# A change to a kernel

A Trainium2 kernel in Tile. Each change is traced through the code before it is run; then its result is given, and at the end why.

## The inputs

From the reference program:

~~~python
kernel_name = 'mk_macaron_d1_jaxref_r4_9d5a06'
~~~

The reference program's inputs, by name, type and shape:

~~~text
L0_attn_x: float32 [4, 1024, 256]
L0_attn_lnq_s: float32 [256]
L0_attn_lnq_b: float32 [256]
L0_attn_Wq: float32 [256, 1024]
L0_attn_bq: float32 [1024]
L0_attn_lnk_s: float32 [256]
L0_attn_lnk_b: float32 [256]
L0_attn_Wk: float32 [256, 1024]
L0_attn_bk: float32 [1024]
L0_attn_lnv_s: float32 [256]
L0_attn_lnv_b: float32 [256]
L0_attn_Wv: float32 [256, 1024]
L0_attn_bv: float32 [1024]
L0_attn_Wo: float32 [1024, 256]
L0_attn_bo: float32 [256]
L0_attn_lnm_s: float32 [256]
L0_attn_lnm_b: float32 [256]
L0_attn_W1: float32 [256, 512]
L0_attn_b1: float32 [512]
L0_attn_W2: float32 [512, 256]
L0_attn_b2: float32 [256]
L0_ffn_gate_W: float32 [256, 8]
L0_ffn_W1: float32 [8, 256, 128]
L0_ffn_b1: float32 [8, 128]
L0_ffn_W2: float32 [8, 128, 256]
L0_ffn_b2: float32 [8, 256]
L0_ffn_Ws1: float32 [256, 128]
L0_ffn_bs1: float32 [128]
L0_ffn_Ws2: float32 [128, 256]
L0_ffn_bs2: float32 [256]
L0_ffn_route_scale: float32 []
~~~

## The kernel

This version passes the check below. Parts that the changes do not touch are left out, as marked.

~~~python
import math
import concourse.bass as bass
import concourse.tile as tile
from concourse import mybir, bass_isa
from concourse.masks import make_identity
F32 = mybir.dt.float32
F16 = mybir.dt.float16
I32 = mybir.dt.int32
AF = mybir.ActivationFunctionType
ALU = mybir.AluOpType
AX = mybir.AxisListType
PSUM = bass.MemoryType.PSUM
P = 128
D = 256
S = 1024
NT = S // P
H = 16
HD = 64
NPAIR = H // 2
E = 8
HID = 128
MH = 512
EPS = 1e-5
CX = 4.0
CXA = 0.125
CQK = 2.0
AQK = CXA * CQK
CV = 256.0
AV = CXA * CV
CWO = 32.0
CW1 = 32.0
CG = 16.0
CW2 = 32.0
NOSYNC = mybir.DependencyInfo(mybir.DependencyClass.NoSync, mybir.DependencyReason.DATA)
ORDER = (8, 0, 1, 2, 3, 4, 5, 6, 7)
BC = 0
KEEP = 1
SPL = 1
OD = 4
TQ = 0
BXF = 1
BWQ = 1
QG = 'sync'
QO = 'sync'
JL = 0.3
BX = 2
AHEAD = 1
KW = 8
FILL = 0.75
JOBS = (0.35, 0.35, 0.35, 0.1)
BLD = 2
BU = 3
BGB = 3
BH = 1
BAT = 2
PR = (0, 200, 50)
XP = 1
AP_ = 1
SY = 3
OY = 0
MY = 0
GELU_C = 0.044715
PN = 1
RB = 1
BWO = 1
HACT = (1,)
BPT = 3
BPK = 4
LT = 1
LV = 3
LD = 5
NV = 2
CM = 256.0
class Job:
    def __init__(self, prep, burst, second, after=None, dep=None):
        self.prep, self.burst, self.second = prep, burst, second
        self.after, self.dep, self.done = after, dep, False
class Kernel:
    def __init__(self, tc, a, nb):
        self.tc, self.nc, self.a, self.nb = tc, tc.nc, a, nb
        self.n = 0
        self.fill, self.owed = [], 0.0
        self.jobs, self.job_owed, self.runner, self.idle = [], 0.0, self.run_jobs(), True
        self.behind = None
        self.before, self.since, self.in_gelu = {}, {}, False
        self.held, self.kept = {}, []
        self.paced = []
    def tile(self, pool, shape, dt, tag, **kw):
        self.n += 1
        return pool.tile(shape, dt, tag=tag, name=f"{tag}_{self.n}", **kw)
    def S_(self):
        return self.tile(self.psS, [P, 1024], F32, "S")[:]
    def F_(self):
        return self.tile(self.psF, [P, 512], F32, "F")
    def run(self):
        tc = self.tc
        with tc.tile_pool(name="const", bufs=1) as self.cp, \
             tc.tile_pool(name="main", bufs=1) as self.mp, \
             tc.tile_pool(name="dram", bufs=1, space=bass.MemoryType.DRAM) as self.dp, \
             tc.tile_pool(name="psS", bufs=2, space=PSUM) as self.psS, \
             tc.tile_pool(name="psA", bufs=1, space=PSUM) as self.psA, \
             tc.tile_pool(name="psF", bufs=3, space=PSUM) as self.psF:
            self.x1d = [self.tile(self.dp, [S, D], F32, f"x1d{b}") for b in range(self.nb)]
            self.gd = self.tile(self.dp, [2 * self.nb, E, S], F32, "gd")
            self.av = self.tile(self.psA, [P, 512], F32, "av")
            self.xa, self.h, self.ln1, self.unbiased = {}, {}, {}, []
            with tc.tile_pool(name="setup", bufs=3) as self.sp:
# ... lines 108 to 121 left out
            with tc.tile_pool(name="att", bufs=1) as self.ap:
# ... lines 123 to 125 left out
                self.finish_jobs(self.last)
    def push(self, rank, g):
        at = len(self.fill)
        while at and self.fill[at - 1][0] > rank:
            at -= 1
        self.fill.insert(at, (rank, g))
        return g
    def pump(self, budget, job_budget):
        self.owed += budget
        while self.owed > 0 and self.fill:
            self.step()
        self.owed = min(self.owed, 1.0)
        self.job_owed += job_budget
        while self.job_owed > 0 and not (self.idle and not self.jobs):
            self.job_step()
        self.job_owed = min(self.job_owed, 1.0)
    def step(self):
        item = self.fill[0]
        c = next(item[1], None)
        if c is None:
            self.fill.remove(item)
        else:
            self.owed -= c
    def job_step(self):
        self.job_owed -= next(self.runner)
    def run_jobs(self):
        last = None
        def prep_next():
            if self.jobs and (self.jobs[0].dep is None or self.jobs[0].dep.done):
                next(self.jobs[0].prep, None)
# ... lines 156 to 162 left out
        while True:
# ... lines 164 to 172 left out
            hp = self.tile(self.mp, [P, 2, E + 1, 512], F16, "hp", bufs=BH)
            for c in job.burst(hp):
                yield c
            yield from end()
            for t in range(4):
                for c in job.second(t, hp):
                    for _ in range(max(1, round(c * PN))):
                        prep_next()
                    yield c
            last = job
    def late(self, i, name):
        if name is not None:
            self.tc.add_manual_dep(i.ins, name, NOSYNC, reason="order")
    def tabled(self, out, in_, func, **kw):
        i = self.nc.scalar.activation(out, in_, func, **kw).ins
        gelu = func == AF.Gelu
        if gelu != self.in_gelu:
            self.before, self.since, self.in_gelu = self.since, {}, gelu
        for name in [self.since["last"]] if func != AF.Tanh and "last" in self.since else self.before.values():
            self.tc.add_manual_dep(i, name, NOSYNC, reason="table order")
        self.since[i.name if func == AF.Tanh else "last"] = i.name
    def drain(self, g=None):
        while self.fill and (g is None or any(x[1] is g for x in self.fill)):
            self.step()
    def finish_jobs(self, jobs):
        while not all(j.done for j in jobs):
            self.job_step()
    def finish(self, g):
        for _ in g:
            pass
    def split_w(self, src, scale, col, name, width):
        nc = self.nc
        C = src.shape[1]
        if name is None:
            hi = self.tile(self.sp, [P, C, width], F16, "sph", bufs=2)
            lo = self.tile(self.sp, [P, C, width], F16, "spl", bufs=2)
        else:
            hi = self.cp.tile([P, C, width], F16, tag=name + "h", name=name + "h")
            lo = self.cp.tile([P, C, width], F16, tag=name + "l", name=name + "l")
        eng = nc.gpsimd if C > 1 and width > E and SPL else nc.vector
        def go():
            for c in range(C):
                x = src[:, c, :]
                if col is None and eng is nc.vector:
                    nc.scalar.mul(hi[:, c, :], x, scale)
                    eng.scalar_tensor_tensor(lo[:, c, :], x, scale, hi[:, c, :], ALU.mult, ALU.subtract)
                else:
                    i = (eng.tensor_scalar(x, x, scale, None, ALU.mult) if col is None else
                         eng.tensor_scalar(x, x, col[:, c:c + 1], scale, ALU.mult, ALU.mult))
                    if eng is nc.vector:
                        self.late(i, self.held.get("router"))
                    nc.scalar.copy(hi[:, c, :], x)
                    eng.tensor_tensor(lo[:, c, :], x, hi[:, c, :], ALU.subtract)
                yield 0
        return hi, lo, go()
    def split_to(self, src, scale, col, dram, at):
        C, width = src.shape[1:]
        hi, lo, g = self.split_w(src, scale, col, None, width)
        yield from g
        for i, t in enumerate((hi, lo)):
            self.nc.sync.dma_start(dram[i, :, at:at + C * width].rearrange("p (c n) -> p c n", c=C), t[:])
    def split_now(self, *args):
        hi, lo, g = self.split_w(*args)
        for _ in g:
            pass
        return hi, lo
    def cols(self, ap, n, name):
        t = self.cp.tile([P, n], F32, tag=name, name=name)
        self.nc.sync.dma_start(t[:], ap.rearrange("(c p) -> p c", p=P), allow_slow_non_contiguous=True)
        return t
    def load_w(self, ap, c, width):
        t = self.tile(self.sp, [P, c, width], F32, "wload")
        self.nc.sync.dma_start(t[:], ap.rearrange("(c p) n -> p c n", p=P))
        return t
    def bias_cols(self, w, bcol, scale, base, name):
        nc = self.nc
        n = base.shape[1]
        out = self.cp.tile([P, n], F32, tag=name, name=name)
        ps = self.av[:, :P]
        for i in range(n):
            for kc in range(2):
                m = nc.tensor.matmul(ps[:, i:i + 1], w[:, kc, i * P:(i + 1) * P], bcol[:, kc:kc + 1],
                                     start=(kc == 0), stop=(kc == 1))
                if kc == 0:
                    self.late(m, self.held["gates"])
        nc.vector.tensor_tensor(out[:], ps[:, :n], base[:], ALU.add)
        nc.vector.tensor_scalar(out[:], out[:], scale, None, ALU.mult)
        return out
    def row_bcast(self, ap, n, name):
        t = self.cp.tile([P, n], F32, tag=name, name=name)
        self.nc.sync.dma_start(t[:], ap.rearrange("(o n) -> o n", o=1).broadcast_to([P, n]))
        return t
    def setup_ffn(self):
        nc, a, cp = self.nc, self.a, self.cp
        self.ident = cp.tile([P, P], F32, tag="ident", name="ident")
        make_identity(nc, self.ident[:])
        gw = self.tile(self.sp, [P, 2, E], F32, "gwl", bufs=1)
        nc.sync.dma_start(gw[:], a["gW"].rearrange("(c p) n -> p c n", p=P))
        self.rs = self.row_bcast(a["rs"], 1, "rs")
        self.mhalf = cp.tile([P, 4, 2], F32, tag="mhalf", name="mhalf")
        nc.gpsimd.memset(self.mhalf[:], -0.5)
        wf = self.tile(self.sp, [P, E + 1, 512], F32, "wf", bufs=1)
        for kc in range(2):
# ... lines 276 to 278 left out
        self.b1 = cp.tile([P, E + 1], F32, tag="b1f", name="b1f")
# ... lines 280 to 283 left out
        b2 = self.tile(self.sp, [E + 1, 1, D], F32, "b2f", bufs=1)
# ... lines 285 to 287 left out
        self.rank = cp.tile([P, E, 4], F32, tag="rank", name="rank")
        nc.gpsimd.iota(self.rank[:], [[-1, E], [0, 4]], base=E, channel_multiplier=0,
                       allow_small_or_imprecise_dtypes=True)
        self.gt3 = cp.tile([P, S], F16, tag="gt3", name="gt3")
        self.b23 = cp.tile([P, D], F16, tag="b23", name="b23")
# ... lines 293 to 296 left out
        self.sel = cp.tile([P, E, P], F16, tag="sel", name="sel")
# ... lines 298 to 302 left out
        self.wfs = cp.tile([P, E + 1, 2, 512], F16, tag="wfs", name="wfs")
# ... lines 304 to 313 left out
        b2h = self.b23[:E + 1]
        nc.scalar.mul(b2h, b2[:, 0, :], CW2)
        nc.scalar.mul(self.b23[32:32 + E + 1], b2[:, 0, :], CW2)
        nc.vector.scalar_tensor_tensor(self.b23[64:64 + E + 1], b2[:, 0, :], CW2, b2h, ALU.mult, ALU.subtract)
    def setup_attention(self):
        nc, a, cp = self.nc, self.a, self.cp
        self.mk = cp.tile([P, 2, P], F16, tag="mk", name="mk")
        nc.gpsimd.memset(self.mk[:], 0.0)
        nc.gpsimd.memset(self.mk[0:1, 0, P - 1:P], -999.0)
        nc.gpsimd.memset(self.mk[0:1, 1, 0:1], 1.0)
        self.low = []
        for n, j in enumerate((0, 0, 1)):
            t = cp.tile([P, 2, S], F16, tag=f"low{n}", name=f"low{n}")
            r = 64 - 64 * j
            nc.gpsimd.memset(t[r:r + 64], 0.0)
            if j == 0:
                nc.gpsimd.memset(t[r:r + 1, 1, :], CM)
            nc.sync.dma_start(t[r + 1:r + 2, 1, S - P:], self.mk[0:1, 0, :])
            nc.sync.dma_start(t[r + 1:r + 2, 0, 0:P], self.mk[0:1, 1, :])
            self.low.append(t)
        self.V = []
        for i in range(NV):
            t = cp.tile([P, NT, 2, 129], F16, tag=f"V{i}", name=f"V{i}")
            nc.gpsimd.memset(t[:, :, :, 64:65], 1.0)
            self.V.append(t)
        yield 0
        self.wqd = self.tile(self.dp, [NPAIR, P, 3, 2, 2, P], F16, "wqd")
        self.bqkv = []
# ... lines 342 to 355 left out
        self.wod = self.tile(self.dp, [2, P, 8 * D], F16, "wod")
        w = self.load_w(a["Wo"], 8, D)
        self.bo = self.row_bcast(a["bo"], D, "bo")
        bv = self.tile(self.sp, [P, NPAIR, P], F32, "bvb", bufs=1)
        nc.vector.tensor_copy(bv[:], self.bqkv[2][:].unsqueeze(2).to_broadcast([P, NPAIR, P]))
        ps = self.av[:, :D]
        for c in range(NPAIR):
            nc.tensor.matmul(ps, bv[:, c, :], w[:, c, :], start=(c == 0), stop=(c == NPAIR - 1))
        nc.vector.scalar_tensor_tensor(self.bo[:], ps, 1.0 / AV, self.bo[:], ALU.mult, ALU.add)
        yield from self.split_to(w, CWO, None, self.wod, 0)
        s = self.cols(a["lnm_s"], 2, "lnms")
        bc = self.cols(a["lnm_b"], 2, "lnmb")
        base = self.cols(a["b1"], 4, "b1base")
        w = self.load_w(a["W1"], 2, MH)
        self.mb1 = self.bias_cols(w, bc, 1.0, base, "mb1")
        hi, lo, g = self.split_w(w, CW1, s, "mw1", MH)
        yield from g
        self.mw1 = hi, lo
        w = self.load_w(a["W2"], 4, D)
        hi, lo, g = self.split_w(w, CW2, None, "mw2", D)
        yield from g
        self.mw2 = hi, lo
        self.mb2 = self.row_bcast(a["b2"], D, "mb2")
    def stats(self, x, mv, r, nb, twice=False):
        nc = self.nc
        for t in range(4):
            st = self.tile(self.mp, [P, 6], F32, "bst", bufs=2)
            nc.vector.bn_stats(st[:], x[:, t, :])
            nc.vector.bn_aggr(mv[:, t, :], st[:])
            if t % 2:
                yield 0
        k = 2 if twice else 1
        v = self.tile(self.mp, [P, 4, 2], F32, "var", bufs=2)[:, :, :k]
        c = 1.0 if twice else CX
        nc.gpsimd.tensor_scalar(v[:, :, 0], mv[:, :, 1], EPS, 1.0 / c ** 2, ALU.add, ALU.mult)
        if twice:
            nc.gpsimd.tensor_scalar(v[:, :, 1], mv[:, :, 1], (1.0 + EPS) / CXA ** 2, EPS ** 2 / CXA ** 2,
                                    ALU.mult, ALU.add)
        nc.gpsimd.tensor_tensor(r[:, :, :k], v, self.mhalf[:, :, :k], ALU.pow)
        nb = nb[:, :, :k]
        nc.gpsimd.tensor_tensor(nb, r[:, :, :k], mv[:, :, 0:1].to_broadcast([P, 4, k]), ALU.mult)
        nc.gpsimd.tensor_scalar(nb, nb, -1.0, 0.0, ALU.mult, ALU.add)
        yield 0
    def ln_tiles(self, name, bufs=2):
        return [self.tile(self.mp, [P, 4, 2], F32, name + n, bufs=bufs) for n in ("mv", "r", "nb")]
    def transposed(self, x, r, nb, xt, dma):
        nc = self.nc
        for g in range(0, 4, 2):
            xn = self.tile(self.mp, [P, 2, D], F32, "ld", bufs=BLD)
# ... lines 405 to 407 left out
            if dma:
                st = self.tile(self.mp, [P, 2, 2, D], F16, "xs", bufs=2)
# ... lines 410 to 424 left out
    def half_tile(self):
        return self.tile(self.mp, [P, 4, 4, P], F16, "xF", bufs=BXF)
    def mm(self, *args, start, **kw):
        i = self.nc.tensor.matmul(*args, start=start, **kw).ins
        if start and self.behind is not None:
            self.tc.add_manual_dep(i, self.behind, NOSYNC, reason="pace")
    def mm3(self, out, wh, wl, xh, xl, first=True, last=True):
        mm = self.mm
        mm(out, wh, xh, start=first, stop=False)
        mm(out, wh, xl, start=False, stop=False)
        mm(out, wl, xh, start=False, stop=last)
    def router(self, xt, slot, half, spread):
# ... lines 437 to 439 left out
        ps = self.S_() if spread else self.F_()
# ... lines 441 to 446 left out
        def psum(i, k=E):
            return scratch[:, i:i + k].rearrange("p e t -> p t e")
        def sbuf(tag, k=E):
            return self.tile(wk, [P, k, n], F32, tag)[:].rearrange("p e t -> p t e")
# ... lines 451 to 481 left out
        if not spread:
            gt = self.tile(wk, [E, 512], F32, "ld", bufs=BLD)
        ps = self.S_() if spread else self.F_()
# ... lines 485 to 494 left out
        last = nc.vector.tensor_tensor(self.gt3[32:32 + E, o], gp, self.gt3[:E, o], ALU.subtract)
        self.held.setdefault("router", last.ins.name)
        yield 0
    def ffn(self, x, slot, half, burst, after, dep=None):
# ... lines 499 to 501 left out
        def prep():
            nonlocal xt
            mv, r, nb = self.ln_tiles("f")
            yield from self.stats(x(), mv, r, nb)
            xt = self.half_tile()
            yield from self.transposed(x(), r[:, :, 0], nb[:, :, 0], xt, not spread)
            yield from self.router(xt, slot, half, spread)
        def burst(hp):
            hs = slice(half * 512, half * 512 + 512)
            for i, e in enumerate(ORDER):
                ps = self.F_()
                for kc in range(2):
                    ks = slice(kc * HID, (kc + 1) * HID)
                    self.mm3(ps[:].rearrange("p (t c) -> p t c", t=4), self.wfs[:, e, 0, ks], self.wfs[:, e, 1, ks],
                             xt[:, :, kc, :], xt[:, :, 2 + kc, :], first=(kc == 0), last=(kc == 1))
                u = self.tile(wk, [P, 512], F32, "u", bufs=BU)[:] if spread else ps[:]
                self.tabled(u, ps[:], AF.Gelu, bias=self.b1[:, e:e + 1], scale=1.0 / (CX * CW1))
                if e == E:
                    nc.scalar.mul(hp[:, 0, e], u, CG)
                    nc.vector.scalar_tensor_tensor(hp[:, 1, e], u, CG, hp[:, 0, e], ALU.mult, ALU.subtract)
                    continue
                if spread:
                    if e % 2 == 0:
                        two = self.S_()
                    gb = two[:, e % 2 * 512:e % 2 * 512 + 512]
                    nc.tensor.matmul(gb, self.sel[:, e, :], self.gt3[:, hs], start=True, stop=True)
                else:
                    gb = self.tile(wk, [P, 512], F32, "gb", bufs=BGB)[:]
                    getattr(nc, QG).dma_start(gb, self.gd[slot, e, hs].unsqueeze(0).broadcast_to([P, 512]))
                nc.vector.tensor_tensor(u, u, gb, ALU.mult)
                nc.scalar.copy(hp[:, 0, e], u)
                nc.vector.tensor_tensor(hp[:, 1, e], u, hp[:, 0, e], ALU.subtract)
            yield BC
        def second(t, hp):
            acc = self.F_()[:, :D]
            ts = slice(t * P, (t + 1) * P)
# ... lines 538 to 548 left out
    def half_of(self, a, half):
        return a[half * 512:half * 512 + 512].rearrange("(t p) d -> p t d", p=P)
    def load_x(self, b, half):
        x = self.tile(self.mp, [P, 4, D], F32, "x", bufs=BX)
        getattr(self.nc, QO).dma_start(x[:], self.half_of(self.a["x"][b], half))
        return x
    def front(self, b, xs=None):
        nc = self.nc
        self.ln1[b] = []
        xs = xs or {}
        def job(half):
            def x():
                if half not in xs:
                    xs[half] = self.load_x(b, half)
                return xs[half]
            def after():
                getattr(nc, QO).dma_start(self.half_of(self.x1d[b], half), x()[:])
                ln = self.ln_tiles("a", 6)
                self.ln1[b].append(ln)
                yield from self.stats(x(), *ln, True)
                if b == 0:
                    yield from self.front_ln(b, half, x())
            return self.ffn(x, 2 * b, half, b == 0, after=after)
        return [job(0), job(1)]
    def front_ln(self, b, half, x=None):
        nc, mp = self.nc, self.mp
        if half == 0:
            self.h[b] = self.tile(mp, [P, NT, D], F32, "h", bufs=2)
            self.xa[b] = self.tile(mp, [P, NT, 4, P], F16, "xA")
        hs = slice(half * 4, half * 4 + 4)
        h, xa = self.h[b][:, hs], self.xa[b][:, hs]
        if x is None:
            x = h
            getattr(nc, QO).dma_start(h, self.half_of(self.x1d[b], half))
        _, r, nb = self.ln1[b][half]
        yield from self.transposed(x, r[:, :, 1], nb[:, :, 1], xa, b > 0)
        for t in range(4):
            nc.gpsimd.tensor_scalar(h[:, t, :], x[:, t, :], r[:, t, 0:1], nb[:, t, 0:1], ALU.mult, ALU.add)
        self.unbiased.append(h)
        if b:
            self.add_bo()
        yield 0
    def add_bo(self):
        for h in self.unbiased:
            self.nc.gpsimd.tensor_tensor(h, h, self.bo[:].unsqueeze(1).to_broadcast([P, 4, D]), ALU.add)
        self.unbiased = []
    def project_qk(self, b, p, i):
        nc = self.nc
        xa = self.xa[b]
        if (b, p) not in self.wq:
            self.load_wq(b, p)
        w = self.wq[b, p]
        st = self.tile(self.ap, [P, 2, S], F16, "qk", bufs=3)
        self.staged[b, p, i] = st
        wh, wl, bias = w[:, i, 0], w[:, i, 1], self.bqkv[i]
        hi, lo = st[:, 0], st[:, 1]
        for g in range(2):
            o = slice(g * 512, g * 512 + 512)
            ps = self.F_()
            for kc in range(2):
                self.mm3(ps[:].rearrange("p (t c) -> p t c", t=4), wh[:, kc], wl[:, kc],
                         xa[:, g * 4:g * 4 + 4, kc, :], xa[:, g * 4:g * 4 + 4, 2 + kc, :],
                         first=(kc == 0), last=(kc == 1))
            nc.vector.tensor_scalar(hi[:, o], ps[:], bias[:, p:p + 1], None, ALU.add)
            nc.vector.scalar_tensor_tensor(lo[:, o], ps[:], bias[:, p:p + 1], hi[:, o], ALU.add, ALU.subtract)
            yield 1.3
    def load_wq(self, b, p):
        w = self.tile(self.mp, [P, 3, 2, 2, P], F16, "wq", bufs=BWQ)
        self.nc.sync.dma_start(w[:], self.wqd[p])
        self.wq[b, p] = w
    def stack(self, q, j):
        dma = self.nc.sync.dma_start
        b, p = divmod(q, NPAIR)
        sq, sk = (self.staged[b, p, i] for i in range(2))
        own, other = slice(j * 64, j * 64 + 64), slice(64 - j * 64, 128 - j * 64)
        AC = self.tile(self.ap, [P, 2, S], F16, f"AC{j}", bufs=2 - j)
        low = self.low[q % 2 if j == 0 else 2]
        dma(AC[own, 0], sq[own, 0])
        dma(AC[own, 1], sk[own, 0])
        dma(AC[other, 0], sq[own, 1])
        dma(AC[other, 1], sk[own, 0])
        dma(low[own, 0], sq[own, 0])
        dma(low[own, 1], sk[own, 1])
        self.stacks[q, j] = AC, low
    def project_v(self, b, p):
        nc = self.nc
        xa = self.xa[b]
        V = self.V[(b * NPAIR + p) % NV]
        w = self.wq.pop((b, p))
        wh, wl = w[:, 2, 0], w[:, 2, 1]
        for g in range(2):
            ps = self.F_()
            for t in range(4):
                for kc in range(2):
                    self.mm3(ps[:, t * P:(t + 1) * P], xa[:, g * 4 + t, kc, :], xa[:, g * 4 + t, 2 + kc, :], wh[:, kc], wl[:, kc],
                             first=(kc == 0), last=(kc == 1))
            src = ps[:].rearrange("p (t j d) -> p t j d", t=4, j=2)
            vs = V[:, g * 4:g * 4 + 4]
            nc.vector.tensor_copy(vs[:, :, :, 0:64], src)
            nc.vector.tensor_tensor(vs[:, :, :, 65:129], src, vs[:, :, :, 0:64], ALU.subtract)
            yield 1.4
    def att_transposed(self, b, p, att):
        nc = self.nc
        st = self.tile(self.ap, [P, 2, S], F16, "pk", bufs=BPK)
        av = att[:].rearrange("p t d -> p (t d)")
        nc.scalar.copy(st[:, 0], av)
        (nc.gpsimd if AP_ else nc.vector).tensor_tensor(st[:, 1], av, st[:, 0], ALU.subtract)
        aT = self.tile(self.ap, [P, 2, S], F16, "aT", bufs=BAT)
        nc.sync.dma_start_transpose(aT[:].rearrange("p i (t c) -> p (i t) c", c=P), st[:].rearrange("p i k -> p (i k)"))
        self.aT[b, p] = aT[:, 0], aT[:, 1]
        yield 0.3
    def maxima(self, q, t):
        nc, ap = self.nc, self.ap
        mm = nc.tensor.matmul
        AC, low = self.stacks[q, 0]
        qs = slice(t * P, (t + 1) * P)
        ps = self.S_()
        for h in range(2):
            hs = slice(h * 512, h * 512 + 512)
            mm(ps[:, hs], AC[:, 0, qs], AC[:, 1, hs], start=True, stop=(h == 0 or t > 0), skip_group_check=True)
        if t == 0:
            mm(ps[:, S - P:], self.mk[:, 1, :], self.mk[:, 0, :], start=False, stop=True, skip_group_check=True)
        if t % 4 == 0:
            self.mx = self.tile(ap, [P, 4], F32, "mx", bufs=2)
        nc.vector.tensor_reduce(self.mx[:, t % 4:t % 4 + 1], ps, AX.X, ALU.max, negate=True)
        if t % 4 == 3:
            tp = self.F_()
            nc.tensor.transpose(tp[:4, :P], self.mx[:], self.ident[:])
            row = self.tile(ap, [4, P], F16, "mrow", bufs=2)
            nc.vector.tensor_scalar(row[:], tp[:4, :P], 1.0 / CM, None, ALU.mult)
            to = low[64:65, 0, (t - 3) * P:(t + 1) * P]
            nc.sync.dma_start(to.rearrange("o (t c) -> o t c", c=P), row[:])
    def scores(self, q, j, c):
        nc, ap = self.nc, self.ap
        mm = nc.tensor.matmul
        AC, low = self.stacks[q, j]
        ps = self.S_()
        pt = self.tile(ap, [P, S], F32, "pt", bufs=BPT)
        if j == 0:
            qs = slice(c // 4 * 512, c // 4 * 512 + 512)
            for h in range(2):
                k = c % 4 * 2 + h
                ks, o = slice(k * P, (k + 1) * P), ps[:, h * 512:h * 512 + 512]
                mm(o, low[:, 1, ks], low[:, 0, qs], start=True, stop=False, skip_group_check=True)
                mi = mm(o, AC[:, 1, ks], AC[:, 0, qs], start=False, stop=True, skip_group_check=True)
            self.tabled(pt[:], ps, AF.Exp)
        else:
            qs = slice(c * P, (c + 1) * P)
            for n, (l, r) in enumerate(((low[:, 0, qs], low[:, 1]), (AC[:, 0, qs], AC[:, 1]))):
                for h in range(2):
                    hs = slice(h * 512, h * 512 + 512)
                    mi = mm(ps[:, hs], l, r[:, hs], start=(n == 0), stop=(n == 1), skip_group_check=True)
            m = self.tile(ap, [P, 1], F32, "dmx", bufs=2)
            nc.vector.tensor_reduce(m[:], ps, AX.X, ALU.max, negate=True)
            self.tabled(pt[:], ps, AF.Exp, bias=m[:])
        self.paced.append(mi.ins.name)
        self.live[q, j, c] = pt
    def turned(self, q, j, c):
        nc = self.nc
        pt = self.live[q, j, c]
        pk = self.tile(self.ap, [P, 2, S], F16, "pk", bufs=BPK)
        nc.scalar.copy(pk[:, 0], pt[:])
        nc.gpsimd.tensor_tensor(pk[:, 1], pt[:], pk[:, 0], ALU.subtract)
        if j:
            pT = self.tile(self.ap, [P, 2 * NT, P], F16, "pT", bufs=2)
            nc.sync.dma_start_transpose(pT[:], pk[:].rearrange("p i k -> p (i k)"))
            pk = pT
        self.live[q, j, c] = pk
    def values(self, q, j, c):
        nc, ap = self.nc, self.ap
        mm = nc.tensor.matmul
        pk = self.live.pop((q, j, c))
        V = self.V[q % NV]
        def add(o, hi, lo, k, first, last):
            v = V[:, k, j, :]
            mm(o[:, 0:65], hi, v[:, 0:65], start=first, stop=False, skip_group_check=True)
            mm(o[:, 0:64], hi, v[:, 65:129], start=False, stop=False, skip_group_check=True)
            mm(o[:, 0:65], lo, v[:, 0:65], start=False, stop=last, skip_group_check=True)
        if q not in self.att:
            self.att[q] = self.tile(ap, [P, NT, P], F32, "at")
        at = self.att[q]
        if j == 0:
            half, n = divmod(c, 4)
            avt = self.av[:, :260].rearrange("p (t d) -> p t d", t=4)
            for t in range(4):
                for h in range(2):
                    ps = slice(h * 512 + t * P, h * 512 + (t + 1) * P)
                    add(avt[:, t], pk[:, 0, ps], pk[:, 1, ps], n * 2 + h, n == 0 and h == 0 and t == 0,
                        n == 3 and h == 1)
            if n == 3:
                rc = self.tile(ap, [P, 4], F32, "rc", bufs=2)
                nc.vector.reciprocal(rc[:], avt[:, :, 64])
                nc.vector.tensor_tensor(at[:, half * 4:half * 4 + 4, 0:64], avt[:, :, 0:64],
                                        rc[:].unsqueeze(2).to_broadcast([P, 4, 64]), ALU.mult)
        else:
            o = self.F_()
            for k in range(NT):
                add(o, pk[:, k, :], pk[:, NT + k, :], k, k == 0, k == NT - 1)
            rc = self.tile(ap, [P, 1], F32, "rd", bufs=2)
            nc.vector.reciprocal(rc[:], o[:, 64:65])
            nc.vector.tensor_scalar(at[:, c, 64:128], o[:, 0:64], rc[:], None, ALU.mult)
    def attention(self):
        self.staged, self.stacks, self.aT, self.live, self.att, self.wq = {}, {}, {}, {}, {}, {}
        NQ = self.nb * NPAIR
        N = NQ * 16
        order = [(0, 0)] + [x for c in range(1, NT) for x in ((0, c), (1, c - 1))] + [(1, NT - 1)]
        chunk = [(q, j, c) for q in range(NQ) for j, c in order]
        fronts, backs = dict(enumerate(self.fronts)), {}
        self.owed = self.job_owed = 0.0
        later = []
        qk, pv = {}, {}
        def at(i, d):
            q, s = divmod(i + d, 16)
            return q if s == 0 and 0 <= q < NQ else None
        def ahead(i):
            q = at(i, 22)
            if q is not None:
                b, p = divmod(q, NPAIR)
                if p == 0 and b > 0:
                    self.finish_jobs(fronts[b])
                    if b - 2 in backs:
                        self.finish_jobs(backs[b - 2])
                    self.push(1, self.front_ln(b, 0))
                    self.push(1, self.front_ln(b, 1))
                qk[q] = self.push(1, self.project_qk(b, p, 0))
            q = at(i, 0)
            if q is not None:
                self.stack(q, 1)
            q = at(i, 16)
            if q is not None:
                qk[q] = self.push(1, self.project_qk(*divmod(q, NPAIR), 1))
            q = at(i, 12)
            if q is not None:
                self.drain(qk[q])
                self.stack(q, 0)
            q = at(i, 11)
            if q is not None:
                pv[q] = self.push(1, self.project_v(*divmod(q, NPAIR)))
            q = at(i, 1)
            if q is not None:
                self.drain(pv[q])
            for t in range(NT):
                q = at(i, 10 - 2 * t)
                if q is not None:
                    with self.tc.high_priority(offset=PR[1]):
                        self.maxima(q, t)
        for i in range(-22, 0):
            ahead(i)
        for k in range(2 if AHEAD else 1, min(3, self.nb)):
            self.jobs += fronts[k]
        for i in range(N + LD):
            if i < N:
                b = chunk[i][0] // NPAIR
            ahead(i)
            if 0 <= i - LT < N:
                with self.tc.high_priority(offset=PR[0]):
                    self.turned(*chunk[i - LT])
            if i < N:
                with self.tc.high_priority(offset=PR[1]):
                    self.scores(*chunk[i])
            self.behind = self.paced[max(0, min(i, N - 1) - KW)]
            self.pump(FILL, JOBS[b % len(JOBS)] if i < N - 16 else JL)
            for j, l in ((0, LV), (1, LD)):
                if 0 <= i - l < N and chunk[i - l][1] == j:
                    q, _, c = chunk[i - l]
                    with self.tc.high_priority(offset=PR[2]):
                        self.values(q, j, c)
                    if j == 1 and c == NT - 1:
                        b, p = divmod(q, NPAIR)
                        self.finish(self.att_transposed(b, p, self.att.pop(q)))
                        if p % 2:
                            later.append((i + OD, b, p))
            if later and (i >= later[0][0] or i == N + LD - 1):
                _, b, p = later.pop(0)
                self.push(2, self.outproj(b, p - 1))
                if p == NPAIR - 1:
                    backs[b] = self.back(b)
                    self.push(2, self.queue(backs[b], b))
                    if b + 3 < self.nb:
                        fronts[b + 3] = self.front(b + 3)
                        self.push(2, self.queue(fronts[b + 3]))
    def outproj(self, b, p):
        nc, mp = self.nc, self.mp
        h = self.h[b]
        w = self.tile(mp, [P, 2, 2, D], F16, "wo", bufs=BWO)
        getattr(nc, QO).dma_start(w[:], self.wod[:, :, p * D:p * D + 2 * D].rearrange("i p (c n) -> p i c n", c=2))
        aT = [self.aT.pop((b, p + c)) for c in range(2)]
        for g in range(4):
            ps = self.F_()
            for t in range(2):
                ts = slice((g * 2 + t) * P, (g * 2 + t + 1) * P)
                for c in range(2):
                    self.mm3(ps[:, t * D:(t + 1) * D], aT[c][0][:, ts], aT[c][1][:, ts], w[:, 0, c], w[:, 1, c],
                             first=(c == 0), last=(c == 1))
                if t == 0 and OY:
                    yield 0.65
            hv = h[:, g * 2:g * 2 + 2, :].rearrange("p t d -> p (t d)")
            nc.vector.scalar_tensor_tensor(hv, ps[:], 1.0 / (AV * CWO), hv, ALU.mult, ALU.add)
            yield 0.65 if OY else 1.3
    def queue(self, jobs, b=None):
        if b == self.nb - 2:
            self.kept = jobs[-KEEP:]
            jobs = jobs[:-KEEP]
        elif b == self.nb - 1 and self.kept:
            jobs = jobs[:2] + self.kept + jobs[2:]
        self.jobs += jobs
        yield 0
    def back(self, b):
        nc, mp = self.nc, self.mp
        h = self.h[b]
        burst = b == self.nb - 1
        def half_h(half):
            return lambda: h[:, half * 4:half * 4 + 4]
        def after(half):
            getattr(nc, QO).dma_start(self.half_of(self.a["out"][b], half), half_h(half)())
            yield 0
        m = [self.mlp(b, half, half_h(half)(), burst) for half in range(2)]
        self.last = [self.ffn(half_h(half), 2 * b + 1, half, burst, lambda half=half: after(half), m[half])
                     for half in range(2)]
        return m + self.last
    def mlp(self, b, half, h, burst):
        nc, mp = self.nc, self.mp
        w1h, w1l = self.mw1
        w2h, w2l = self.mw2
        xt, direct = None, burst
        def prep():
            nonlocal xt
            mv, r, nb = self.ln_tiles("f")
            yield from self.stats(h, mv, r, nb)
            xt = self.half_tile()
            yield from self.transposed(h, r[:, :, 0], nb[:, :, 0], xt, not direct)
            for g in range(0, 4, 2):
                y = self.tile(mp, [P, 2, D], F32, "ld", bufs=BLD)
                getattr(nc, QO).dma_start(y[:], self.half_of(self.x1d[b], half)[:, g:g + 2])
                hv = h[:, g:g + 2, :]
                nc.gpsimd.tensor_tensor(hv, hv, y[:], ALU.add)
                nc.gpsimd.tensor_tensor(hv, hv, self.mb2[:].unsqueeze(1).to_broadcast([P, 2, D]), ALU.add)
                yield 0
        def burst(hp):
            for c in range(4):
                cs = slice(c * P, (c + 1) * P)
                ps = self.F_()
                for kc in range(2):
                    self.mm3(ps[:].rearrange("p (t c) -> p t c", t=4), w1h[:, kc, cs], w1l[:, kc, cs],
                             xt[:, :, kc, :], xt[:, :, 2 + kc, :], first=(kc == 0), last=(kc == 1))
                v = self.tile(mp, [P, 512], F32, "u", bufs=BU)[:]
                u = ps[:]
                nc.scalar.activation(u, u, AF.Identity, bias=self.mb1[:, c:c + 1], scale=1.0 / (CX * CW1))
                nc.scalar.activation(v, u, AF.Square)
                nc.vector.scalar_tensor_tensor(v, v, 1.0 / GELU_C, u, ALU.add, ALU.mult)
                self.tabled(v, v, AF.Tanh, scale=GELU_C * math.sqrt(2.0 / math.pi))
                nc.vector.scalar_tensor_tensor(u, v, 1.0, u, ALU.add, ALU.mult)
                nc.scalar.mul(hp[:, 0, c], u, CG / 2)
                nc.vector.scalar_tensor_tensor(hp[:, 1, c], u, CG / 2, hp[:, 0, c], ALU.mult, ALU.subtract)
                yield MY
        def second(t, hp):
            acc = self.F_()[:, :D]
            ts = slice(t * P, (t + 1) * P)
            for c in range(4):
                self.mm3(acc, hp[:, 0, c, ts], hp[:, 1, c, ts], w2h[:, c, :], w2l[:, c, :],
                         first=(c == 0), last=(c == 3))
            hv = h[:, t, :]
            nc.vector.scalar_tensor_tensor(hv, acc, 1.0 / (CG * CW2), hv, ALU.mult, ALU.add)
            yield 1.3
        return Job(prep(), burst, second)
_MAP = {"x": "L0_attn_x", "gW": "L0_ffn_gate_W", "W1f": "L0_ffn_W1", "b1f": "L0_ffn_b1", "W2f": "L0_ffn_W2",
        "b2f": "L0_ffn_b2", "Ws1": "L0_ffn_Ws1", "bs1": "L0_ffn_bs1", "Ws2": "L0_ffn_Ws2", "bs2": "L0_ffn_bs2",
# ... lines 916 to 919 left out
def kernel(**inputs):
# ... lines 921 to 925 left out
    for short, name in _MAP.items():
# ... lines 927 to 930 left out
        aps[short] = nc.dram_tensor(f"in_{name}_dram", v.shape, mybir.dt.from_np(v.dtype), kind="ExternalInput").ap()
    shape = arrays["in_L0_attn_x_dram"].shape
    aps["out"] = nc.dram_tensor("out_0_dram", shape, F32, kind="ExternalOutput").ap()
# ... lines 934 to 938 left out
~~~

## The check

Each version is built for the chip and then run in the instruction-level simulator with its race detector on. The run must end, and the outputs must be finite and agree with the reference within bounds. A version can fail by a data race, a semaphore race, a deadlock, NaN or inf, wrong values, a read of memory that it has not written, or a refusal by the build. The simulator fills memory that was never written with NaN and refuses most reads of bytes that still belong to an earlier tile. Tile gives a tile its slot at its first write; tiles of one tag take their slots in the order in which the code first writes them, while other ready work may be reordered; a deadlock over slots is found when the kernel is built.

## Change 1, to the kernel above

~~~diff
--- before.py
+++ after.py
@@ -38,7 +38,7 @@
 SPL = 1
 OD = 4
 TQ = 0
-BXF = 1
+BXF = 2
 BWQ = 1
 QG = 'sync'
 QO = 'sync'
@@ -49,8 +49,8 @@
 FILL = 0.75
 JOBS = (0.35, 0.35, 0.35, 0.1)
 BLD = 2
-BU = 3
-BGB = 3
+BU = 2
+BGB = 2
 BH = 1
 BAT = 2
 PR = (0, 200, 50)
@@ -68,7 +68,9 @@
 BPK = 4
 LT = 1
 LV = 3
-LD = 5
+LD = 6
+LQ = 3
+DR = 2
 NV = 2
 CM = 256.0
 class Job:
@@ -84,7 +86,7 @@
         self.behind = None
         self.before, self.since, self.in_gelu = {}, {}, False
         self.held, self.kept = {}, []
-        self.paced = []
+        self.paced, self.queued, self.deferred, self.now = [], None, [], 0
     def tile(self, pool, shape, dt, tag, **kw):
         self.n += 1
         return pool.tile(shape, dt, tag=tag, name=f"{tag}_{self.n}", **kw)
@@ -183,6 +185,18 @@
     def late(self, i, name):
         if name is not None:
             self.tc.add_manual_dep(i.ins, name, NOSYNC, reason="order")
+    def dma(self, out, in_, turn=False):
+        start = self.nc.sync.dma_start_transpose if turn else self.nc.sync.dma_start
+        i = start(out, in_)
+        self.late(i, self.queued)
+        self.queued = i.ins.name
+    def defer(self, steps, f):
+        self.deferred.append((self.now + steps, f))
+    def due(self, i):
+        self.now = i
+        for x in [x for x in self.deferred if x[0] <= i]:
+            self.deferred.remove(x)
+            x[1]()
     def tabled(self, out, in_, func, **kw):
         i = self.nc.scalar.activation(out, in_, func, **kw).ins
         gelu = func == AF.Gelu
@@ -322,11 +336,11 @@
         nc.gpsimd.memset(self.mk[0:1, 0, P - 1:P], -999.0)
         nc.gpsimd.memset(self.mk[0:1, 1, 0:1], 1.0)
         self.low = []
-        for n, j in enumerate((0, 0, 1)):
+        for n in range(4):
             t = cp.tile([P, 2, S], F16, tag=f"low{n}", name=f"low{n}")
-            r = 64 - 64 * j
+            r = 64 - n % 2 * 64
             nc.gpsimd.memset(t[r:r + 64], 0.0)
-            if j == 0:
+            if r:
                 nc.gpsimd.memset(t[r:r + 1, 1, :], CM)
             nc.sync.dma_start(t[r + 1:r + 2, 1, S - P:], self.mk[0:1, 0, :])
             nc.sync.dma_start(t[r + 1:r + 2, 0, 0:P], self.mk[0:1, 1, :])
@@ -368,13 +382,10 @@
         base = self.cols(a["b1"], 4, "b1base")
         w = self.load_w(a["W1"], 2, MH)
         self.mb1 = self.bias_cols(w, bc, 1.0, base, "mb1")
-        hi, lo, g = self.split_w(w, CW1, s, "mw1", MH)
-        yield from g
-        self.mw1 = hi, lo
+        self.mwd = self.tile(self.dp, [2, P, 2 * 2 * MH], F16, "mwd")
+        yield from self.split_to(w, CW1, s, self.mwd, 0)
         w = self.load_w(a["W2"], 4, D)
-        hi, lo, g = self.split_w(w, CW2, None, "mw2", D)
-        yield from g
-        self.mw2 = hi, lo
+        yield from self.split_to(w, CW2, None, self.mwd, 2 * MH)
         self.mb2 = self.row_bcast(a["b2"], D, "mb2")
     def stats(self, x, mv, r, nb, twice=False):
         nc = self.nc
@@ -592,50 +603,49 @@
         for h in self.unbiased:
             self.nc.gpsimd.tensor_tensor(h, h, self.bo[:].unsqueeze(1).to_broadcast([P, 4, D]), ALU.add)
         self.unbiased = []
-    def project_qk(self, b, p, i):
+    def load_wqk(self, b, p):
+        w = self.tile(self.mp, [P, 2, 2, 2, P], F16, "wqk")
+        self.dma(w[:], self.wqd[p, :, :2])
+        self.wq[b, p, 0] = w
+    def load_wv(self, b, p):
+        w = self.tile(self.mp, [P, 2, 2, P], F16, "wv")
+        self.dma(w[:], self.wqd[p, :, 2])
+        self.wq[b, p, 1] = w
+    def project_qk(self, b, p):
         nc = self.nc
         xa = self.xa[b]
-        if (b, p) not in self.wq:
-            self.load_wq(b, p)
-        w = self.wq[b, p]
-        st = self.tile(self.ap, [P, 2, S], F16, "qk", bufs=3)
-        self.staged[b, p, i] = st
-        wh, wl, bias = w[:, i, 0], w[:, i, 1], self.bqkv[i]
-        hi, lo = st[:, 0], st[:, 1]
-        for g in range(2):
-            o = slice(g * 512, g * 512 + 512)
-            ps = self.F_()
-            for kc in range(2):
-                self.mm3(ps[:].rearrange("p (t c) -> p t c", t=4), wh[:, kc], wl[:, kc],
-                         xa[:, g * 4:g * 4 + 4, kc, :], xa[:, g * 4:g * 4 + 4, 2 + kc, :],
-                         first=(kc == 0), last=(kc == 1))
-            nc.vector.tensor_scalar(hi[:, o], ps[:], bias[:, p:p + 1], None, ALU.add)
-            nc.vector.scalar_tensor_tensor(lo[:, o], ps[:], bias[:, p:p + 1], hi[:, o], ALU.add, ALU.subtract)
-            yield 1.3
-    def load_wq(self, b, p):
-        w = self.tile(self.mp, [P, 3, 2, 2, P], F16, "wq", bufs=BWQ)
-        self.nc.sync.dma_start(w[:], self.wqd[p])
-        self.wq[b, p] = w
+        w = self.wq.pop((b, p, 0))
+        st = self.tile(self.ap, [P, 2, 2, S], F16, "qk")
+        self.staged[b, p] = st
+        for i in range(2):
+            wh, wl, bias = w[:, i, 0], w[:, i, 1], self.bqkv[i]
+            hi, lo = st[:, i, 0], st[:, i, 1]
+            for g in range(2):
+                o = slice(g * 512, g * 512 + 512)
+                ps = self.F_()
+                for kc in range(2):
+                    self.mm3(ps[:].rearrange("p (t c) -> p t c", t=4), wh[:, kc], wl[:, kc],
+                             xa[:, g * 4:g * 4 + 4, kc, :], xa[:, g * 4:g * 4 + 4, 2 + kc, :],
+                             first=(kc == 0), last=(kc == 1))
+                nc.vector.tensor_scalar(hi[:, o], ps[:], bias[:, p:p + 1], None, ALU.add)
+                nc.vector.scalar_tensor_tensor(lo[:, o], ps[:], bias[:, p:p + 1], hi[:, o], ALU.add, ALU.subtract)
+                yield 1.3
     def stack(self, q, j):
-        dma = self.nc.sync.dma_start
-        b, p = divmod(q, NPAIR)
-        sq, sk = (self.staged[b, p, i] for i in range(2))
+        st = self.staged[divmod(q, NPAIR)]
         own, other = slice(j * 64, j * 64 + 64), slice(64 - j * 64, 128 - j * 64)
-        AC = self.tile(self.ap, [P, 2, S], F16, f"AC{j}", bufs=2 - j)
-        low = self.low[q % 2 if j == 0 else 2]
-        dma(AC[own, 0], sq[own, 0])
-        dma(AC[own, 1], sk[own, 0])
-        dma(AC[other, 0], sq[own, 1])
-        dma(AC[other, 1], sk[own, 0])
-        dma(low[own, 0], sq[own, 0])
-        dma(low[own, 1], sk[own, 1])
+        AC = self.tile(self.ap, [P, 2, S], F16, f"AC{j}", bufs=2)
+        low = self.low[q % 2 * 2 + j]
+        parts = st[own].rearrange("p i l s -> p (i l) s")
+        self.dma(AC[own], st[own, :, 0])
+        self.dma(AC[other], parts[:, 1:3])
+        self.dma(low[own], parts[:, 0:4:3])
         self.stacks[q, j] = AC, low
     def project_v(self, b, p):
         nc = self.nc
         xa = self.xa[b]
         V = self.V[(b * NPAIR + p) % NV]
-        w = self.wq.pop((b, p))
-        wh, wl = w[:, 2, 0], w[:, 2, 1]
+        w = self.wq.pop((b, p, 1))
+        wh, wl = w[:, 0], w[:, 1]
         for g in range(2):
             ps = self.F_()
             for t in range(4):
@@ -653,10 +663,11 @@
         av = att[:].rearrange("p t d -> p (t d)")
         nc.scalar.copy(st[:, 0], av)
         (nc.gpsimd if AP_ else nc.vector).tensor_tensor(st[:, 1], av, st[:, 0], ALU.subtract)
-        aT = self.tile(self.ap, [P, 2, S], F16, "aT", bufs=BAT)
-        nc.sync.dma_start_transpose(aT[:].rearrange("p i (t c) -> p (i t) c", c=P), st[:].rearrange("p i k -> p (i k)"))
-        self.aT[b, p] = aT[:, 0], aT[:, 1]
-        yield 0.3
+        def turn():
+            aT = self.tile(self.ap, [P, 2, S], F16, "aT", bufs=BAT)
+            self.dma(aT[:].rearrange("p i (t c) -> p (i t) c", c=P), st[:].rearrange("p i k -> p (i k)"), True)
+            self.aT[b, p] = aT[:, 0], aT[:, 1]
+        self.defer(DR, turn)
     def maxima(self, q, t):
         nc, ap = self.nc, self.ap
         mm = nc.tensor.matmul
@@ -677,7 +688,7 @@
             row = self.tile(ap, [4, P], F16, "mrow", bufs=2)
             nc.vector.tensor_scalar(row[:], tp[:4, :P], 1.0 / CM, None, ALU.mult)
             to = low[64:65, 0, (t - 3) * P:(t + 1) * P]
-            nc.sync.dma_start(to.rearrange("o (t c) -> o t c", c=P), row[:])
+            self.defer(DR, lambda: self.dma(to.rearrange("o (t c) -> o t c", c=P), row[:]))
     def scores(self, q, j, c):
         nc, ap = self.nc, self.ap
         mm = nc.tensor.matmul
@@ -709,11 +720,11 @@
         pk = self.tile(self.ap, [P, 2, S], F16, "pk", bufs=BPK)
         nc.scalar.copy(pk[:, 0], pt[:])
         nc.gpsimd.tensor_tensor(pk[:, 1], pt[:], pk[:, 0], ALU.subtract)
-        if j:
-            pT = self.tile(self.ap, [P, 2 * NT, P], F16, "pT", bufs=2)
-            nc.sync.dma_start_transpose(pT[:], pk[:].rearrange("p i k -> p (i k)"))
-            pk = pT
         self.live[q, j, c] = pk
+    def turn(self, q, j, c):
+        pT = self.tile(self.ap, [P, 2 * NT, P], F16, "pT", bufs=3)
+        self.dma(pT[:], self.live[q, j, c][:].rearrange("p i k -> p (i k)"), True)
+        self.live[q, j, c] = pT
     def values(self, q, j, c):
         nc, ap = self.nc, self.ap
         mm = nc.tensor.matmul
@@ -748,7 +759,7 @@
             nc.vector.reciprocal(rc[:], o[:, 64:65])
             nc.vector.tensor_scalar(at[:, c, 64:128], o[:, 0:64], rc[:], None, ALU.mult)
     def attention(self):
-        self.staged, self.stacks, self.aT, self.live, self.att, self.wq = {}, {}, {}, {}, {}, {}
+        self.staged, self.stacks, self.aT, self.live, self.att, self.wq, self.wo = {}, {}, {}, {}, {}, {}, {}
         NQ = self.nb * NPAIR
         N = NQ * 16
         order = [(0, 0)] + [x for c in range(1, NT) for x in ((0, c), (1, c - 1))] + [(1, NT - 1)]
@@ -761,7 +772,11 @@
             q, s = divmod(i + d, 16)
             return q if s == 0 and 0 <= q < NQ else None
         def ahead(i):
-            q = at(i, 22)
+            self.due(i)
+            q = at(i, 27)
+            if q is not None:
+                self.load_wqk(*divmod(q, NPAIR))
+            q = at(i, 24)
             if q is not None:
                 b, p = divmod(q, NPAIR)
                 if p == 0 and b > 0:
@@ -770,29 +785,27 @@
                         self.finish_jobs(backs[b - 2])
                     self.push(1, self.front_ln(b, 0))
                     self.push(1, self.front_ln(b, 1))
-                qk[q] = self.push(1, self.project_qk(b, p, 0))
-            q = at(i, 0)
-            if q is not None:
-                self.stack(q, 1)
+                qk[q] = self.push(1, self.project_qk(b, p))
             q = at(i, 16)
             if q is not None:
-                qk[q] = self.push(1, self.project_qk(*divmod(q, NPAIR), 1))
-            q = at(i, 12)
+                self.drain(qk[q])
+            q = at(i, 14)
             if q is not None:
-                self.drain(qk[q])
-                self.stack(q, 0)
-            q = at(i, 11)
+                for j in range(2):
+                    self.stack(q, j)
+                self.load_wv(*divmod(q, NPAIR))
+            q = at(i, 10)
             if q is not None:
                 pv[q] = self.push(1, self.project_v(*divmod(q, NPAIR)))
             q = at(i, 1)
             if q is not None:
                 self.drain(pv[q])
             for t in range(NT):
-                q = at(i, 10 - 2 * t)
+                q = at(i, 12 - 2 * t)
                 if q is not None:
                     with self.tc.high_priority(offset=PR[1]):
                         self.maxima(q, t)
-        for i in range(-22, 0):
+        for i in range(-27, 0):
             ahead(i)
         for k in range(2 if AHEAD else 1, min(3, self.nb)):
             self.jobs += fronts[k]
@@ -806,6 +819,9 @@
             if i < N:
                 with self.tc.high_priority(offset=PR[1]):
                     self.scores(*chunk[i])
+            if 0 <= i - LQ < N and chunk[i - LQ][1]:
+                with self.tc.high_priority(offset=PR[0]):
+                    self.turn(*chunk[i - LQ])
             self.behind = self.paced[max(0, min(i, N - 1) - KW)]
             self.pump(FILL, JOBS[b % len(JOBS)] if i < N - 16 else JL)
             for j, l in ((0, LV), (1, LD)):
@@ -815,9 +831,13 @@
                         self.values(q, j, c)
                     if j == 1 and c == NT - 1:
                         b, p = divmod(q, NPAIR)
-                        self.finish(self.att_transposed(b, p, self.att.pop(q)))
+                        self.att_transposed(b, p, self.att.pop(q))
+                        if p % 2:
+                            self.load_wo(b, p - 1)
                         if p % 2:
                             later.append((i + OD, b, p))
+            if i == N + LD - 1:
+                self.due(i + DR)
             if later and (i >= later[0][0] or i == N + LD - 1):
                 _, b, p = later.pop(0)
                 self.push(2, self.outproj(b, p - 1))
@@ -827,11 +847,14 @@
                     if b + 3 < self.nb:
                         fronts[b + 3] = self.front(b + 3)
                         self.push(2, self.queue(fronts[b + 3]))
+    def load_wo(self, b, p):
+        w = self.tile(self.mp, [P, 2, 2, D], F16, "wo", bufs=BWO)
+        self.dma(w[:], self.wod[:, :, p * D:p * D + 2 * D].rearrange("i p (c n) -> p i c n", c=2))
+        self.wo[b, p] = w
     def outproj(self, b, p):
         nc, mp = self.nc, self.mp
         h = self.h[b]
-        w = self.tile(mp, [P, 2, 2, D], F16, "wo", bufs=BWO)
-        getattr(nc, QO).dma_start(w[:], self.wod[:, :, p * D:p * D + 2 * D].rearrange("i p (c n) -> p i c n", c=2))
+        w = self.wo.pop((b, p))
         aT = [self.aT.pop((b, p + c)) for c in range(2)]
         for g in range(4):
             ps = self.F_()
@@ -857,6 +880,12 @@
         nc, mp = self.nc, self.mp
         h = self.h[b]
         burst = b == self.nb - 1
+        if burst:
+            self.mw = []
+            for i in range(2):
+                t = self.tile(self.ap, [P, 2 * NT, P], F16, "pT", bufs=3)[:].rearrange("p (l c) n -> p l (c n)", l=2)
+                self.dma(t, self.mwd[:, :, i * 2 * MH:(i + 1) * 2 * MH].rearrange("l p n -> p l n"))
+                self.mw.append(t)
         def half_h(half):
             return lambda: h[:, half * 4:half * 4 + 4]
         def after(half):
@@ -868,8 +897,7 @@
         return m + self.last
     def mlp(self, b, half, h, burst):
         nc, mp = self.nc, self.mp
-        w1h, w1l = self.mw1
-        w2h, w2l = self.mw2
+        w1, w2 = None, None
         xt, direct = None, burst
         def prep():
             nonlocal xt
@@ -885,11 +913,20 @@
                 nc.gpsimd.tensor_tensor(hv, hv, self.mb2[:].unsqueeze(1).to_broadcast([P, 2, D]), ALU.add)
                 yield 0
         def burst(hp):
+            nonlocal w1, w2
+            if direct:
+                w1, w2 = self.mw
+            else:
+                w = hp[:, :, 4:8].rearrange("p l c n -> p l (c n)")
+                nc.sync.dma_start(w, self.mwd[:].rearrange("l p n -> p l n"))
+                w1, w2 = w[:, :, :2 * MH], w[:, :, 2 * MH:]
+            w1 = w1.rearrange("p l (c n) -> p l c n", c=2)
+            w2 = w2.rearrange("p l (c n) -> p l c n", c=4)
             for c in range(4):
                 cs = slice(c * P, (c + 1) * P)
                 ps = self.F_()
                 for kc in range(2):
-                    self.mm3(ps[:].rearrange("p (t c) -> p t c", t=4), w1h[:, kc, cs], w1l[:, kc, cs],
+                    self.mm3(ps[:].rearrange("p (t c) -> p t c", t=4), w1[:, 0, kc, cs], w1[:, 1, kc, cs],
                              xt[:, :, kc, :], xt[:, :, 2 + kc, :], first=(kc == 0), last=(kc == 1))
                 v = self.tile(mp, [P, 512], F32, "u", bufs=BU)[:]
                 u = ps[:]
@@ -905,7 +942,7 @@
             acc = self.F_()[:, :D]
             ts = slice(t * P, (t + 1) * P)
             for c in range(4):
-                self.mm3(acc, hp[:, 0, c, ts], hp[:, 1, c, ts], w2h[:, c, :], w2l[:, c, :],
+                self.mm3(acc, hp[:, 0, c, ts], hp[:, 1, c, ts], w2[:, 0, c, :], w2[:, 1, c, :],
                          first=(c == 0), last=(c == 3))
             hv = h[:, t, :]
             nc.vector.scalar_tensor_tensor(hv, acc, 1.0 / (CG * CW2), hv, ALU.mult, ALU.add)
~~~

### Trace

1. The hunks in order.
 - Constants: `BXF` 2, `BU`/`BGB` 2, `LD` 6; new `LQ` 3, `DR` 2.
 - `dma` chains sync DMAs by NOSYNC edges. `defer`/`due` postpone closures.
 - `low` becomes four tiles.
 - The MLP weights go to a DRAM tile `mwd` instead of const `mw1`/`mw2`.
 - Tag `wq` splits into `wqk` and `wv`, one slot each. `qk` becomes one [P,2,2,S] tile, and `AC1` gets two slots.
 - `stack` uses three wider DMAs.
 - `att_transposed` and the `mrow` DMA are deferred. `turn` is split from `turned`, with `pT` bufs=3.
 - The `ahead` offsets change, and `load_wo` is issued earlier.
 - `back` fills two `pT` tiles with weights. The other MLP jobs load weights into `hp[:, :, 4:8]`.

2. SBUF per partition.
 - Const: `low` +4096, `mw1`/`mw2` −8192.
 - Main: `xF` +4096, `u` and `gb` −2048 each if `wk` is main. `wqk` 2048 plus `wv` 1024 equals the old `wq` 3072.
 - Att: `qk` 12288 to 8192, `AC1` +4096, `pT` +4096.
 - The sum is 0 at the attention peak. The setup phase shrinks.
 - `wk` itself is left out. With bufs reduced in any pool, only `xF` against `u`/`gb` could shift. This does not point to an overflow.

3. `stack` layout. `"p i l s -> p (i l) s"` gives 0 = q hi, 1 = q lo, 2 = k hi, 3 = k lo.
 - `AC[own] <- st[own, :, 0]` gives q hi, k hi, as before.
 - `parts[:, 1:3]` gives q lo, k hi, the old `other` half.
 - `parts[:, 0:4:3]` selects 0 and 3, q hi and k lo, two rows matching `low[own]`.
 - Dim 0 is still the partition of both sides, so the Trainium skill's "SBUF — State Buffer" rule that partitions come from dim 0 holds.

4. Are the four `low` tiles initialised for the right head? n=0,2 have r=64 and n=1,3 have r=0. The index `q % 2 * 2 + j` sends j=0 to 0/2 and j=1 to 1/3. Rows 64..127 (j=0) or 0..63 (j=1) are memset, and the other half is filled by `stack`. `if r:` puts CM only where j=0. No unwritten row remains.

5. Does the deferred maximum row arrive before its reader? `maxima` runs at step 16q−12+2t. For t=3 that is 16q−6, with the DMA at 16q−4; `scores` (0,0) at 16q is the first reader. For t=7 it is 16q+2, with the DMA at 16q+4; c=4 is chunk index 7, step 16q+7. The lambda binds `to` and `row` of its own call. Both rows are traced before their reads, so Tile tracks the dependence.

6. Reuse of `AC0`, `AC1` and `low`: `stack(q)` is at 16q−14. The last reader of head q−2 is `scores` at 16(q−2)+15 = 16q−17. Every reader is traced first.

7. Weights and `qk`.
 - `load_wqk(q)` is at 16q−27, pushed at −24, drained by −16; the next load is at 16q−11.
 - `load_wv(q)` is at −14, drained at −1; the next is at 16q+2.
 - The `qk` tile is written by 16q−16 and read at −14; the next writer is pushed at 16q−8.
 - For q=0, `range(-27, 0)` reaches −27, so the first load exists.

8. `V` has two tiles. The last `values` of head q−2 is at 16(q−2)+15+6 = 16q−11. `project_v(q)` is pushed in `ahead(16q−10)`, one step later. For `xA`, `project_v(q−1)` is pushed at 16q−26 and `front_ln` at 16q−24, both rank 1, so the older generator ends first.

9. `pk` has four slots. Chunk k is written at k+1 and read at k+3, by `values` (j=0) or `turn` (j=1). At step i = 16q+21 `att_transposed` adds `st`, read at i+2. The following order is st, i, i+1, i+2, i+3. Chunk i+2's tile, at step i+3, needs chunk i−1's, read at i+2. Chunk i+3's needs `st`, read at i+2. No write precedes the reader it needs.

10. `pT` has three slots. The j=1 indices are 2,4,...,14,15. Index 15 turns at 18, when 12 and 14 are live; 10 was read at 16. Index 18 turns at 21 with 14 already read at 20. `back` takes two tiles at N+5, after the last `values`. That closes too.

11. `aT` keeps two slots, while the third transpose comes at 16Q+23 (Q even, the head after an odd one). Is `outproj`, pushed after the pump of 16Q+9, fully traced by then? Starting with owed 1.0 before step 6:
 - v steps at 6 and 6, leaving −1.05.
 - qk pieces at 8, 10, 11, 13.
 - outproj pieces at 15, 17, 18, 20, leaving −0.95.

 The `project_v` pushed at 22 comes too late to delay it. The second half places v at 22 and 24 and qk at 26, 27, 29, 31, so owed recovers to 1.0 by the next cycle. The margin is three steps. Costs inside `transposed` at a batch change are partly left out and could use some of it; nothing printed shows that they do.

12. `wo` has one slot: `load_wo` at 16Q+5, the earlier `outproj` ended at about 16(Q−2)+20. `outproj` pops `aT` after its turn at +2. At the last step `self.due(i + DR)` runs before `later.pop(0)`, so both entries exist.

13. `at` has one slot. It is read at 16q+21. Head q+1 first writes it at 16q+16+5+3 (j=0) or 16q+16+2+6 (j=1), both 16q+24.

14. `mwd` is [2,P,2048]. W1 fills 0..1023 (2×512) and W2 1024..2047 (4×256), each for hi and lo. `hp[:, :, 4:8]` is 4×512 = 2048 columns, and the MLP writes `hp` only at c=0..3, so weights and activations are disjoint. `hp` is allocated after the previous job's `second`. In the last batch `pT` reshapes to [P,2,1024] twice, matching W1 and W2. `direct = burst` is bound before `def burst`, and `self.mw` is set before the MLP jobs are made.

15. Do the NOSYNC edges close a cycle? Each edge goes from an earlier traced DMA to a later one, and steps 6 to 13 show that every slot release is also earlier in the trace. No cycle arises. They replace no wait. All transposes still issue from sync, one stream, so the corruption described in the Trainium skill's "DMA: Bandwidth & Descriptors" for two transposing streams is not introduced.

16. No fault was found. The riskiest new access is the deferred `aT` write with two slots, closed by the pump count in step 11. Next is `V` reuse, closed by the −11/−10 pair. A remaining doubt is builder handling of the stepped slice and left-out yields. The forecast is a pass.

Verdict before the run: it passes the check (chance of passing: 82 in 100).

### Result

The version deadlocked.

~~~text
DeadlockException: Deadlock detected!
Tile aT_661_4676 (needed by I-4677, InstDmaTransposeAnt from kernel.py::190) is waiting for a slot of tag 'aT' of pool 'att' (bufs=2); all of that tag's slots are held by aT_388_2734, aT_536_3740.
Tile gb_735_5185 (needed by I-5186, InstDMACopy from kernel.py::541) is waiting for a slot of tag 'gb' of pool 'main' (bufs=2); all of that tag's slots are held by gb_731_5159, gb_733_5172.
Tile pk_685_4829 (needed by I-4830, InstTensorCopy from kernel.py::721) is waiting for a slot of tag 'pk' of pool 'att' (bufs=4); all of that tag's slots are held by pk_647_4552, pk_654_4606, pk_662_4678, pk_678_4809.
Tile S_710_5026 (needed by I-5027, InstMatmult from kernel.py::679) is waiting for a slot of tag 'S' of pool 'psS' (bufs=2); all of that tag's slots are held by S_700_4933, S_707_5006.
Tile pt_701_4934 (needed by I-4941, InstActivation from kernel.py::201) is waiting for a slot of tag 'pt' of pool 'att' (bufs=3); all of that tag's slots are held by pt_680_4813, pt_687_4833, pt_695_4916.
Tile x_2069_14503 (needed by I-14504, InstDMACopy from kernel.py::564) is waiting for a slot of tag 'x' of pool 'main' (bufs=2); all of that tag's slots are held by x_467_3237, x_758_5290.
If the tiles on a line above must be live at the same time, raise bufs= for their tag or give some of them another tag.
  line 971, in kernel: with tile.TileContext(nc, schedule_with_timeline_sim=True) as tc:
~~~

## Trying a fix

`aT_661_4676` is the third `aT` tile, head 2, turned in `due(55)`. Slots of `aT_388` and `aT_536` need all four pieces of `outproj(0, 0)`. Step 11 assumes `owed` 1.0, but drains charge it: 13.2 by step 0, then 2.8 at 15 and 5.2 at 16. After step 32's drain it is about −5.2. Then v runs at 38, 40; qk at 42, 44, 46, 47; outproj at 49, 51, 53. `project_v`, rank 1, arrives at 54 and takes that pump, so piece four is traced after the turn that it must free. `bufs=BAT` with the `ahead` offsets and deferral sets this off; `dma`'s chain stalls `pk`, then `pt`, `S` and `gb`. A repair must trace the whole `outproj` before the turn. Draining there needs no SBUF and also protects `wo`.

~~~diff
--- before.py
+++ after.py
@@ -88,4 +88,5 @@
         self.held, self.kept = {}, []
         self.paced, self.queued, self.deferred, self.now = [], None, [], 0
+        self.projecting = ()
     def tile(self, pool, shape, dt, tag, **kw):
         self.n += 1
@@ -665,4 +666,5 @@
         (nc.gpsimd if AP_ else nc.vector).tensor_tensor(st[:, 1], av, st[:, 0], ALU.subtract)
         def turn():
+            self.drain(self.projecting)
             aT = self.tile(self.ap, [P, 2, S], F16, "aT", bufs=BAT)
             self.dma(aT[:].rearrange("p i (t c) -> p (i t) c", c=P), st[:].rearrange("p i k -> p (i k)"), True)
@@ -841,5 +843,5 @@
             if later and (i >= later[0][0] or i == N + LD - 1):
                 _, b, p = later.pop(0)
-                self.push(2, self.outproj(b, p - 1))
+                self.projecting = self.push(2, self.outproj(b, p - 1))
                 if p == NPAIR - 1:
                     backs[b] = self.back(b)
~~~

Each even head's turn at 16Q+23 now follows every read of the two older `aT` tiles, whatever `owed` holds; odd heads drain nothing. At that step only `project_v`, whose `V` readers are already traced, and rank 2 work can be in `fill`, since qk and `front_ln` were drained at a multiple of 16. No SBUF is added. The remaining risk is a second slot fault in the job or last-batch code, partly left out, that this deadlock hid. Chance of passing: 80 in 100.

The patched version passed the check.

The run confirms the patch for the check; the patched version was not run on a chip. The patch cures the fault: the drain traces `outproj` before the turn, giving up only the pacing of the pieces that it drains. "`bufs=BAT` with the `ahead` offsets and deferral sets this off" is wrong: `bufs=BAT` is unchanged and the chain in `dma` is the trigger. "must trace the whole `outproj` before the turn" is too narrow, since unchaining that transpose would also break the cycle.

## Why change 1 failed

The rule: a DMA in the chain that waits for a slot may not precede, in the trace, a reader of that slot which itself depends on later members of the chain. It follows from `self.late(i, self.queued)` and from tiles of one tag being first written in code order.

Here the dependence on later members comes through `values` at step 58, which needs a chained `pT`. Its `F` tile precedes that of the last `outproj` piece, which is traced at about step 65. That piece is also paced by `self.behind`, a score matmul. The message lists no `F` tile, so this link rests on the code and the rule.

A like count of the kernel before the change also puts the third `aT` transpose, at step 52, before the last `outproj` pieces. That kernel passed: its transposes had no chain, so the late one held back no DMA of another tag by an order edge.

On a chip. The build stops while the instructions are being ordered, so no program exists and nothing reaches a chip.

The trace in hindsight. Step 11 went wrong: "Starting with owed 1.0 before step 6". That is the rested state; the first trips were never run. `self.owed = self.job_owed = 0.0`, the loop `range(-27, 0)` without pumps and `self.owed -= c` inside `step` show the debt. "The margin is three steps" is therefore false for the first pair. "The `project_v` pushed at 22 comes too late to delay it" is false there too: the one pushed at step 54 takes that step's pump. The step looked for a shortfall only at a batch change, but the failure needs none.

Step 15 then said "every slot release is also earlier in the trace" and "No cycle arises". It inherited the wrong count. It did name a sufficient condition, yet never asked what the new chain holds back if one release comes later. Step 16 called the `aT` write closed by the count in step 11, which does not close it. Step 12 likewise put the first `outproj` end too early, at about step 52, where the count gives about 65; that is still before the next `load_wo` at 69. The `hp`, `low`, `pk` and `pT` counts stand.

To carry over. When DMAs are newly chained by order edges, check that every reader freeing a slot for a chained DMA is traced before it, or else depends on no later member of the chain, also not through the first-write order of another tag. Run budget-paced generators from their real starting balance, including work charged by `drain` before the first pump, not only from the steady state.
